# A change to a kernel

A Trainium2 kernel in raw Bass. Each change is traced through the code before it is run; then its result is given, and at the end why.

## The inputs

From the reference program:

~~~python
kernel_name = 'mk_adaln_ffn_d2_seqx_r4_35e4f6'
~~~

The reference program's inputs, by name, type and shape:

~~~text
x: float32 [8, 256, 1024]
itok_B_1_14: int32 [8]
itok_B_1_7: int32 [8]
L0_cond_weight: float32 [16, 1024, 1024]
L0_ffn_gamma: float32 [1024]
L0_ffn_beta: float32 [1024]
L0_ffn_w1: float32 [1024, 1024]
L0_ffn_b1: float32 [1024]
L0_ffn_w3: float32 [1024, 1024]
L0_ffn_b3: float32 [1024]
L1_cond_weight: float32 [1024, 1024]
L1_cond_bias: float32 [1024]
L1_cond_lora_a_weights: float32 [8, 16, 1024]
L1_cond_lora_b_weights: float32 [8, 1024, 16]
L1_cond_scaling_factors: float32 [8]
L1_ffn_W_res: float32 [16, 1024]
L1_ffn_W_pre: float32 [4, 1024]
L1_ffn_W_post: float32 [4, 1024]
L1_ffn_H_res_base: float32 [4, 4]
L1_ffn_H_pre_base: float32 [4]
L1_ffn_H_post_base: float32 [4]
L1_ffn_gate: float32 [1]
L1_ffn_W_branch: float32 [256, 256]
~~~

## The kernel

This version passes the check below. Parts that the changes do not touch are left out, as marked.

~~~python
from contextlib import ExitStack
import concourse.bass as bass
from concourse import mybir
F32 = mybir.dt.float32
F32R = mybir.dt.float32r
BF16 = mybir.dt.bfloat16
I32 = mybir.dt.int32
ALU = mybir.AluOpType
ACT = mybir.ActivationFunctionType
AX = mybir.AxisListType
P = 128
LN_EPS = 1e-5
# ... lines 13 to 18 left out
def adaln_ffn(nc, x_tok, x_tr, cond_w, ids_cond, ids_lora, gamma, beta, w1, b1, w3, b3, base_w, base_w_nat,
              lora_a, lora_bt, lora_b_nat, bias_row, bias_col, scaling, head_w, head_base, gate, branch_w, out):
    NB, _, NTOK, D = x_tok.shape
    KC = D // P
    PAIRS = KC // 2
    S = NTOK * P
    NT = NB * NTOK
    H2 = D // 2
    NA, RANK = lora_bt.shape[0], lora_bt.shape[1]
    NS = 4
    C = D // NS
    NH = head_w.shape[2]
# ... lines 31 to 38 left out
    SEL_BANK = 4
# ... lines 40 to 42 left out
    x1_dram = nc.dram_tensor("x1_scratch", (NT, P, D), F32).ap()
    y_dram = nc.dram_tensor("y_scratch", (NT, P, D), F32).ap()
# ... lines 45 to 47 left out
    def wait(eng, sem, n):
        if isinstance(n, int) and n <= 0:
            return
        eng.wait_ge(sem, n)
    with ExitStack() as ctx:
# ... lines 53 to 55 left out
        stage = [sb_in(part_s, f"stage{i}", [P, D], F32) for i in range(2 * KC)]
# ... lines 57 to 60 left out
        w_hi = [sb_in(part_w, f"w_hi{i}", [P, 2, D], F32R) for i in range(PAIRS)]
        w_lo = [sb_in(part_w, f"w_lo{i}", [P, 2, D], F32R) for i in range(PAIRS)]
        rest = ctx.enter_context(ExitStack())
        def sb(name, shape, dt):
            return sb_in(rest, name, shape, dt)
        def sem(name):
# ... lines 67 to 72 stand in the diff
        xT_hi = sb("xT_hi", [P, KC, S], F32R)
        xT_lo = sb("xT_lo", [P, KC, S], F32R)
        x1n = [sb(f"x1n{t}", [P, D], F32) for t in range(NTOK)]
        y = [sb(f"y{t}", [P, D], F32) for t in range(NTOK)]
        ident = sb("ident", [P, P], F32)
# ... lines 78 to 82 left out
        gate_c = sb("gate_c", [P, 4], F32)
        round_c = sb("round_c", [P, 2], F32)
# ... lines 85 to 87 left out
        x_raw = [sa(f"x_raw{i}", [P, 2, S], F32) for i in range(PAIRS)]
        w1q = sa("w1q", [P, KC, D], BF16)
        w3q = sa("w3q", [P, KC, D], BF16)
        vecs = sa("vecs", [P, 6, D], F32)
        V_GAMMA, V_BETA, V_SW1, V_B1, V_SW3, V_B3 = range(6)
        hbuf = [sa(f"hbuf{t}", [P, D], F32) for t in range(NTOK)]
        gbuf = [sa(f"gbuf{t}", [P, D], F32) for t in range(NTOK)]
        x1buf = [sa(f"x1buf{t}", [P, D], F32) for t in range(NTOK)]
        xres = sa("xres", [P, NTOK, D], F32)
        qT = [sa(f"qT{t}", [P, KC, P], BF16) for t in range(NTOK)]
        bnst = sa("bnst", [P, NTOK, 12], F32)
        lnst = sa("lnst", [P, NTOK, 12], F32)
# ... lines 100 to 105 left out
        estage = sb("estage", [LZ, D + NH], F32)
        es = sb("es", [P, D + NH], F32R)
# ... lines 108 to 149 left out
        vec_ld, bias_ld, ids_ld, ones_set = sem("vec_ld"), sem("bias_ld"), sem("ids_ld"), sem("ones_set")
# ... lines 151 to 153 left out
        st_max, st_inv, st_q, st_T, st_ev = sem("st_max"), sem("st_inv"), sem("st_q"), sem("st_T"), sem("st_ev")
# ... lines 155 to 157 left out
        wld = [sem(f"wld{i}") for i in range(PAIRS)]
        whi_done, wlo_done, l0_pair, l0_evac = sem("whi_done"), sem("wlo_done"), sem("l0_pair"), sem("l0_evac")
        ln_step, ln_sqrt, q1_done, q2_done = sem("ln_step"), sem("ln_sqrt"), sem("q1_done"), sem("q2_done")
        t1_done, e1_done, m1_done, o1_done = sem("t1_done"), sem("e1_done"), sem("m1_done"), sem("o1_done")
# ... lines 162 to 186 left out
        gate_step, gate_exp = sem("gate_step"), sem("gate_exp")
# ... lines 188 to 195 left out
        SK_OPS = 12
        B_ITERS = 12
        @block.sync
        def _(sp):
# ... lines 200 to 205 stand in the diff
                else:
# ... lines 207 to 214 stand in the diff
            def load_stage(m):
                sp.dma_start(stage[m][:, :], (w1, w3)[m // KC][m % KC]).then_inc(st_ld[m], 16)
            def load_nat(c):
                sp.wait_ge(st_T, 2 * (c + 1))
                sp.dma_start(stage[c][:, :], base_w_nat[c]).then_inc(st_ld[c], 16)
# ... lines 220 to 223 left out
            def load_scales(w, v):
                sp.wait_ge(swst, 16 * (w + 1))
                sp.dma_start(vecs[:, v, :], sw_dram[w:w + 1].rearrange("w c p -> w (c p)").to_broadcast([P, D])
                             ).then_inc(swld, 16)
            def load_xres(s):
                wait(sp, x1_done, NTOK * s)
                sp.dma_start(xres[:, :, :], x_tok[bass.ds(s, 1), :, :, :].rearrange("a p t n -> (a p) t n")).then_inc(xr_ld, 16)
            def store_x1(s, t):
# ... lines 232 to 259 stand in the diff
            load_nat(1)
            load_w(2, 1)
            store_scales(1)
            load_nat(2)
            load_nat(3)
            load_w(2, 2)
            load_scales(1, V_SW3)
            load_nat(4)
            load_nat(5)
            load_w(2, 3)
            load_nat(6)
            load_nat(7)
            def step_a(s):
                load_w(s + 1, 0)
                load_w(s + 1, 1)
                store_x1(s - 2, 0)
                load_w(s + 1, 2)
                store_x1(s - 2, 1)
                load_w(s + 1, 3)
                load_xres(s - 1)
            def step_a_base(s):
# ... lines 281 to 283 left out
                load_w(s + 1, 0)
# ... lines 285 to 287 left out
                load_w(s + 1, 1)
                load_base(3)
                load_w(s + 1, 2)
                load_w(s + 1, 3)
# ... lines 292 to 300 left out
            def load_x1n(b, t):
                sp.wait_ge(x1_st[t], b * 16 + 16)
                wait(sp, xt_done, b * 4 + (2 * t - 2))
                sp.dma_start(x1n[t][:, :], x1_dram[bass.ds(NTOK * b + t, 1), :, :].rearrange("a p n -> (a p) n")
                             ).then_inc(x1n_ld[t], 16)
            def load_lora(b):
                a = sp.value_load(ids[0:1, 1, bass.ds(b, 1)], min_val=0, max_val=NA - 1)
                wait(sp, a_lo, b)
                sp.dma_start(a_st[:, :, :], lora_a[bass.ds(a, 1), :, :, :].rearrange("a p c r -> (a p) c r")).then_inc(a_ld, 16)
                wait(sp, e_lo, b)
                for r in (0, 32, 64):
                    sp.dma_start(estage[r:r + RANK, 0:D], lora_bt[bass.ds(a, 1), :, :].rearrange("a r n -> (a r) n")).then_inc(e_ld, 16)
                    sp.dma_start(estage[r:r + RANK, D:D + NH], c_dram[bass.ds(a, 1), :, :].rearrange("a r n -> (a r) n")).then_inc(e_ld, 16)
                    sp.dma_start(e_scale[r:r + RANK, :], scaling[bass.ds(a, 1), :].to_broadcast([RANK, 1])).then_inc(e_ld, 16)
# ... lines 315 to 329 left out
            sp.wait_ge(l0_pair, PAIRS * NB - 1)
# ... lines 331 to 338 left out
            for r in (RANK, 32 + RANK, 64 + RANK):
                sp.dma_start(estage[r:r + 1, 0:D], bias_row).then_inc(b_ld, 16)
                sp.dma_start(estage[r:r + 1, D:D + NH], cb_dram).then_inc(b_ld, 16)
# ... lines 342 to 361 left out
            sp.wait_ge(wlo_done, PAIRS)
# ... lines 363 to 387 left out
        def _(pool):
# ... lines 389 to 392 left out
            def split_lo(pr):
                pool.wait_ge(whi_done, pr + 1)
                nc.gpsimd.tensor_tensor(w_lo[pr][:, :, :], w_raw[pr][:, :, :], w_hi[pr][:, :, :],
                                        ALU.subtract).then_inc(wlo_done, 1)
            def add_b3(s):
                pool.wait_ge(xr_ld, 16 * (s + 1))
                for t in range(NTOK):
                    nc.gpsimd.tensor_tensor(xres[:, t, :], xres[:, t, :], vecs[:, V_B3, :], ALU.add).then_inc(xb3_done, 1)
            pool.wait_ge(bias_ld, 16 * 2)
# ... lines 402 to 414 left out
            pool.wait_ge(l0_pair, PAIRS * NB)
# ... lines 416 to 426 left out
        def _(act):
            def split_hi(pr):
                act.wait_ge(wld[pr], 32 * HALF + 16)
                nc.scalar.activation(w_hi[pr][:, :, :], w_raw[pr][:, :, :], ACT.Copy).then_inc(whi_done, 1)
            def evac_stage(m):
                wq = (w1q, w3q)[m // KC]
# ... lines 433 to 439 stand in the diff
                wait(act, t1_done, 4 * (s - 1) + 2 * t + 2)
                nc.scalar.activation(hbuf[t][:, :].rearrange("p (b n) -> p b n", b=2), PS[:, 2 * t:2 * t + 2, :],
                                     ACT.Copy).then_inc(l0_evac, 1)
            def ln_root(s, t):
                j = NTOK * s + t
                act.wait_ge(ln_step, LN_OPS * j + 4)
                nc.scalar.activation(lnst[:, t, 3:4], lnst[:, t, 2:3], ACT.Sqrt).then_inc(ln_sqrt, 1)
            def quant1(s, t):
                act.wait_ge(ln_step, LN_OPS * (NTOK * s + t + 1))
                nc.scalar.activation(hbuf[t][:, :], hbuf[t][:, :], ACT.Identity, bias=round_c[:, 0:1],
                                     scale=lnst[:, t, 9:10]).then_inc(q1_done, 1)
            def gelu(s, t):
                act.wait_ge(g_pre, NTOK * s + t + 1)
                nc.scalar.activation(gbuf[t][:, :], gbuf[t][:, :], ACT.Gelu).then_inc(g_act, 1)
            def quant2(s, t):
                act.wait_ge(g_step, G_OPS * (NTOK * s + t + 1))
                nc.scalar.activation(gbuf[t][:, :], gbuf[t][:, :], ACT.Identity, bias=round_c[:, 0:1],
                                     scale=q2st[:, t, 2:3]).then_inc(q2_done, 1)
            def evac_T(s, t, which):
                done, ev = (t1_done, e1_done) if which == 1 else (t3_done, e3_done)
                if which == 1:
                    wait(act, m3_done, 4 * (s - 1) + 2 * t + 2)
                else:
                    act.wait_ge(m1_done, 4 * s + 2 * t + 2)
                for h in range(2):
                    act.wait_ge(done, 4 * s + 2 * t + h + 1)
                    nc.scalar.activation(qT[t][:, 4 * h:4 * h + 4, :],
# ... lines 467 to 472 stand in the diff
                    for v, src in ((V_GAMMA, gamma), (V_BETA, beta)):
# ... lines 474 to 505 stand in the diff
            def composites_1():
                act.wait_ge(v_mm, KC)
                nc.scalar.activation(vsb[0:NH, :].rearrange("p (b n) -> p b n", b=2), PS[0:NH, O_BANK:O_BANK + 2, :],
                                     ACT.Copy).then_inc(v_sb, 1)
            def composites_2():
                act.wait_ge(c_mm, 2)
                nc.scalar.activation(csb[:, 0, :], PS[:, O_BANK, 0:NH], ACT.Copy).then_inc(c_sb, 1)
                nc.scalar.activation(csb[0:1, 1, :], PS[0:1, O_BANK, NH:2 * NH], ACT.Copy).then_inc(c_sb, 1)
                act.wait_ge(v_T, 1)
                act.wait_ge(ones_set, 2)
                nc.scalar.activation(av_hi[:, :, VC:VC + NH], PS[:, O_BANK + 1, 0:KC * NH].rearrange("p (c n) -> p c n", c=KC),
                                     ACT.Copy).then_inc(v_hi, 1)
            def evac_xT(b, t):
                for h in range(2):
                    act.wait_ge(xt_done, 4 * b + 2 * t + h + 1)
                    wait(act, l1_done, 4 * (b - 1) + 2 * t + 2)
                    nc.scalar.activation(xT_hi[:, 4 * h:4 * h + 4, t * P:(t + 1) * P],
                                         PS[:, T_BANK + h, :].rearrange("p (c n) -> p c n", c=4), ACT.Copy).then_inc(xh_done, 1)
            def step_a(s):
                if s == 3:
                    composites_1()
                ln_root(s - 1, 0)
                evac_T(s - 2, 0, 3)
                if s == HALF:
                    split_hi(2)
                quant1(s - 1, 0)
                if s == 3:
                    composites_2()
                ln_root(s - 1, 1)
                evac_T(s - 2, 1, 3)
                quant1(s - 1, 1)
                if s == HALF:
                    split_hi(3)
                evac_T(s - 1, 0, 1)
                if s == HALF - 1:
                    split_hi(0)
                evac_T(s - 1, 1, 1)
                gelu(s - 1, 0)
                quant2(s - 1, 0)
# ... lines 545 to 557 left out
            def lora_hi(b):
                act.wait_ge(a_ld, 16 * (b + 1))
                wait(act, ll_done, b)
                nc.scalar.activation(av_hi[:, :, 0:RANK], a_st[:, :, :], ACT.Copy).then_inc(a_hi, 1)
            def stack_hi(b):
                act.wait_ge(e_ld, 16 * 9 * (b + 1))
                wait(act, l1_done, 4 * b)
                wait(act, lg_done, b)
# ... lines 566 to 571 left out
            def evac_y(b, t):
                for h in range(2):
                    act.wait_ge(l1_done, 4 * b + 2 * t + h + 1)
                    wait(act, y_st[t], 16 * b)
# ... lines 576 to 582 left out
            def head_exp(b):
                act.wait_ge(hd_step, HD_OPS * b + 11)
                nc.scalar.activation(hp[:, NTOK * b:NTOK * (b + 1), :, :], sm[:, :, :, :], ACT.Exp).then_inc(hd_exp, 1)
# ... lines 586 to 592 left out
            def evac_xp(b):
                act.wait_ge(xpT_done, b + 1)
                wait(act, br_done, b)
# ... lines 596 to 598 left out
            gelu(NB - 2, 1)
            evac_T(NB - 2, 0, 3)
            quant1(NB - 1, 0)
            quant2(NB - 2, 1)
            evac_T(NB - 2, 1, 3)
            ln_root(NB - 1, 1)
            evac_T(NB - 1, 0, 1)
            quant1(NB - 1, 1)
            gelu(NB - 1, 0)
            evac_T(NB - 1, 1, 1)
            quant2(NB - 1, 0)
            evac_T(NB - 1, 0, 3)
            gelu(NB - 1, 1)
            quant2(NB - 1, 1)
            evac_T(NB - 1, 1, 3)
# ... lines 614 to 634 left out
            def exponentials(g):
                act.wait_ge(sk_step, SK_OPS * g + 2)
                nc.scalar.activation(hres[g][:, :, :, :], skz[:, :, :, :], ACT.Exp, scale=INV_TAU).then_inc(sk_exp, 1)
                act.wait_ge(sk_step, SK_OPS * g + 3)
                nc.scalar.activation(ska[:, 1], ska[:, 0], ACT.Ln).then_inc(sk_exp, 1)
# ... lines 640 to 645 stand in the diff
            exponentials(0)
            for b in range(NB // 2, NB - 1):
                step_b(b)
            step_b(NB - 1, last=True)
            def post_block(n, tile):
                wait(act, pm_done, n - 1)
# ... lines 652 to 654 left out
            def mix_block(k):
                wait(act, pm_done, AHEAD + k - BLK + 1)
# ... lines 657 to 693 left out
        def _(pe):
            pe.wait_ge(id_set, 1)
            def l0(s, pr):
                pe.wait_ge(wld[pr], 32 * s + 32 + (16 if s >= HALF else 0))
                if pr == 0:
                    wait(pe, l0_evac, NTOK * s)
                for c in range(2):
                    for t in range(NTOK):
                        for h in range(2):
                            mm = pe.matmul(PS[:, 2 * t + h, :], x_raw[pr][:, c, t * P:(t + 1) * P],
                                           w_raw[pr][:, c, h * H2:(h + 1) * H2],
                                           start=(pr == 0 and c == 0), stop=(pr == PAIRS - 1 and c == 1))
                mm.then_inc(l0_pair, 1)
# ... lines 707 to 725 stand in the diff
                    pe.wait_ge(xl_done, 2 + h + 1)
                elif t == 1:
                    pe.wait_ge(e1_done if which == 1 else e3_done, 4 * s + h + 1)
                elif which == 1:
                    wait(pe, e3_done, 4 * (s - 1) + 2 + h + 1)
                else:
                    pe.wait_ge(e1_done, 4 * s + 2 + h + 1)
# ... lines 733 to 738 stand in the diff
                    pe.wait_ge(o1_done, 4 * s + 2 + h + 1)
            def transposes(s, t, which):
                q, done, src = (q1_done, t1_done, hbuf) if which == 1 else (q2_done, t3_done, gbuf)
                pe.wait_ge(q, NTOK * s + t + 1)
                for h in range(2):
                    t_bank_free(s, t, which, h)
                    for c in range(4):
                        tr = pe.transpose(PS[:, T_BANK + h, c * P:(c + 1) * P],
                                          src[t][:, (4 * h + c) * P:(4 * h + c + 1) * P], ident[:, :])
                    tr.then_inc(done, 1)
            def product(s, t, which):
                ev, done, wq = (e1_done, m1_done, w1q) if which == 1 else (e3_done, m3_done, w3q)
                pe.wait_ge(ev, 4 * s + 2 * t + 2)
                for h in range(2):
                    o_bank_free(s, t, which, h)
                    for c in range(KC):
                        mm = pe.matmul(PS[:, O_BANK + h, :], qT[t][:, c, :], wq[:, c, h * H2:(h + 1) * H2],
                                       start=(c == 0), stop=(c == KC - 1))
                    mm.then_inc(done, 1)
            for pr in range(PAIRS):
# ... lines 759 to 777 stand in the diff
            def composites_1():
                pe.wait_ge(misc_ld, 5 * 16)
                pe.wait_ge(o1_done, 4 * 2)
                for c in range(KC):
                    pe.wait_ge(st_ld[c], 16 * 2)
                    for h in range(2):
                        mm = pe.matmul(PS[0:NH, O_BANK + h, :], w24[:, c, :], stage[c][:, h * H2:(h + 1) * H2],
                                       start=(c == 0), stop=(c == KC - 1))
                    mm.then_inc(v_mm, 1)
            def composites_2():
                pe.wait_ge(v_sb, 1)
                for c in range(KC):
                    mm = pe.matmul(PS[:, O_BANK, 0:NH], bnat[:, c * P:(c + 1) * P], w24[:, c, :],
                                   start=(c == 0), stop=(c == KC - 1))
                mm.then_inc(c_mm, 1)
                for c in range(KC):
                    mm = pe.matmul(PS[0:1, O_BANK, NH:2 * NH], bcol[:, c:c + 1], w24[:, c, :],
                                   start=(c == 0), stop=(c == KC - 1))
                mm.then_inc(c_mm, 1)
                for c in range(KC):
                    tr = pe.transpose(PS[:, O_BANK + 1, c * NH:(c + 1) * NH], vsb[0:NH, c * P:(c + 1) * P], ident[0:NH, 0:NH])
                tr.then_inc(v_T, 1)
            def step_a(s):
                transposes(s - 2, 0, 3)
                l0(s, 0)
                if s == 3:
                    composites_2()
                    l0(s, 1)
                    pe.wait_ge(c_sb, 2)
                    pe.wait_ge(v_lo, 1)
                product(s - 2, 0, 3)
                transposes(s - 2, 1, 3)
                if s != 3:
                    l0(s, 1)
                product(s - 2, 1, 3)
                transposes(s - 1, 0, 1)
                l0(s, 2)
                product(s - 1, 0, 1)
                transposes(s - 1, 1, 1)
                l0(s, 3)
# ... lines 818 to 822 left out
            def x_transposes(b, t):
                pe.wait_ge(x1n_ld[t], 16 * (b + 1))
                for h in range(2):
                    if t == 0 and isinstance(b, int) and b == 0:
                        pe.wait_ge(e1_done, 4 * (NB - 2) + 2 + h + 1)
# ... lines 828 to 831 left out
                    for c in range(4):
                        tr = pe.transpose(PS[:, T_BANK + h, c * P:(c + 1) * P],
                                          x1n[t][:, (4 * h + c) * P:(4 * h + c + 1) * P], ident[:, :])
                    tr.then_inc(xt_done, 1)
# ... lines 836 to 863 left out
            def heads(b):
                wait(pe, xpl_done, b)
# ... lines 866 to 871 left out
            def branch_transposes(b):
                for t in range(NTOK):
                    pe.wait_ge(xp_step, 8 * b + 7 + t)
                    for c in range(2):
                        tr = pe.transpose(PS[:, LG_BANK, (2 * t + c) * P:(2 * t + c + 1) * P], xp[t][:, c * P:(c + 1) * P],
                                          ident[:, :])
                tr.then_inc(xpT_done, 1)
# ... lines 879 to 908 left out
            pe.wait_ge(wlo_done, PAIRS)
# ... lines 910 to 1012 left out
        def _(dve):
            nc.vector.memset(round_c[:, 0:1], ROUND)
            nc.vector.memset(round_c[:, 1:2], -ROUND).then_inc(ones_set, 1)
            nc.vector.memset(av_hi[:, :, :].bitcast(F32), 0.0)
            nc.vector.memset(av_lo[:, :, :].bitcast(F32), 0.0).then_inc(ones_set, 1)
            def quantise_stage(m):
                for u in (m, m + 1):
                    dve.wait_ge(st_ld[u], 16)
                    nc.vector.tensor_reduce(wsc[:, 0, u:u + 1], stage[u][:, :], AX.X, ALU.max,
                                            apply_absolute_value=True).then_inc(st_max, 1)
                for u in (m, m + 1):
                    dve.wait_ge(st_max, 2 * m + 1 + u - m)
                    nc.vector.tensor_scalar(wsc[:, 1, u:u + 1], wsc[:, 0, u:u + 1], 1.0 / QMAX, Q_FLOOR,
                                            ALU.mult, ALU.max).then_inc(st_max, 1)
                for u in (m, m + 1):
                    dve.wait_ge(st_max, 2 * m + 3 + u - m)
                    nc.vector.reciprocal(wsc[:, 2, u:u + 1], wsc[:, 1, u:u + 1]).then_inc(st_inv, 1)
                for u in (m, m + 1):
                    dve.wait_ge(st_inv, u + 1)
                    nc.vector.tensor_scalar(stage[u][:, :], stage[u][:, :], wsc[:, 2, u:u + 1], ROUND,
                                            ALU.mult, ALU.add).then_inc(st_q, 1)
            def centre(s, t):
                k = LN_OPS * (NTOK * s + t)
                h = hbuf[t]
                dve.wait_ge(l0_evac, NTOK * s + t + 1)
                nc.vector.bn_stats(bnst[:, t, 0:6], h[:, 0:H2]).then_inc(ln_step, 1)
                nc.vector.bn_stats(bnst[:, t, 6:12], h[:, H2:D]).then_inc(ln_step, 1)
                dve.wait_ge(ln_step, k + 2)
                nc.vector.memset(lnst[:, t, 10:11], 0.0)
                nc.vector.bn_aggr(lnst[:, t, 0:2], bnst[:, t, :]).then_inc(ln_step, 1)
                dve.wait_ge(ln_step, k + 3)
                nc.vector.tensor_scalar(lnst[:, t, 2:3], lnst[:, t, 1:2], LN_EPS, None, ALU.add).then_inc(ln_step, 1)
                nc.vector.scalar_tensor_tensor(out=h[:, :], in0=h[:, :], scalar=lnst[:, t, 0:1], in1=vecs[:, V_GAMMA, :],
                                               op0=ALU.subtract, op1=ALU.mult).then_inc(ln_step, 1)
            def normalise(s, t):
                k = LN_OPS * (NTOK * s + t)
                h = hbuf[t]
                dve.wait_ge(ln_sqrt, NTOK * s + t + 1)
                nc.vector.reciprocal(lnst[:, t, 4:5], lnst[:, t, 3:4]).then_inc(ln_step, 1)
                dve.wait_ge(ln_step, k + 6)
                nc.vector.tensor_scalar(lnst[:, t, 5:6], lnst[:, t, 4:5], lnst[:, t, 4:5], lnst[:, t, 2:3],
                                        ALU.mult, ALU.mult).then_inc(ln_step, 1)
                dve.wait_ge(ln_step, k + 7)
                nc.vector.tensor_scalar(lnst[:, t, 5:6], lnst[:, t, 5:6], -0.5, 1.5, ALU.mult, ALU.add).then_inc(ln_step, 1)
                dve.wait_ge(ln_step, k + 8)
                nc.vector.tensor_scalar(lnst[:, t, 6:7], lnst[:, t, 5:6], lnst[:, t, 4:5], None, ALU.mult).then_inc(ln_step, 1)
                dve.wait_ge(ln_step, k + 9)
                nc.vector.scalar_tensor_tensor(out=h[:, :], in0=h[:, :], scalar=lnst[:, t, 6:7], in1=vecs[:, V_BETA, :],
                                               op0=ALU.mult, op1=ALU.add).then_inc(ln_step, 1)
                dve.wait_ge(ln_step, k + 10)
                nc.vector.tensor_reduce(lnst[:, t, 7:8], h[:, :], AX.X, ALU.max, apply_absolute_value=True).then_inc(ln_step, 1)
                dve.wait_ge(ln_step, k + 11)
                nc.vector.tensor_scalar(lnst[:, t, 8:9], lnst[:, t, 7:8], 1.0 / QMAX, Q_FLOOR,
                                        ALU.mult, ALU.max).then_inc(ln_step, 1)
                dve.wait_ge(ln_step, k + 12)
                nc.vector.reciprocal(lnst[:, t, 9:10], lnst[:, t, 8:9]).then_inc(ln_step, 1)
            def layer_norm(s, t):
                centre(s, t)
                normalise(s, t)
            def scale_w1(s, t):
                j = NTOK * s + t
                g = gbuf[t]
                wait(dve, t3_done, 4 * (s - 1) + 2 * t + 2)
                for h in range(2):
                    dve.wait_ge(m1_done, 2 * j + h + 1)
                    nc.vector.scalar_tensor_tensor(out=g[:, h * H2:(h + 1) * H2], in0=PS[:, O_BANK + h, :],
                                                   scalar=lnst[:, t, 8:9], in1=vecs[:, V_SW1, h * H2:(h + 1) * H2],
                                                   op0=ALU.mult, op1=ALU.mult).then_inc(o1_done, 1)
                dve.wait_ge(o1_done, 2 * j + 2)
                nc.vector.tensor_tensor(g[:, :], g[:, :], vecs[:, V_B1, :], ALU.add).then_inc(g_pre, 1)
            def range_w1(s, t):
                j = NTOK * s + t
                g = gbuf[t]
                dve.wait_ge(g_act, j + 1)
                nc.vector.tensor_reduce(q2st[:, t, 0:1], g[:, :], AX.X, ALU.max, apply_absolute_value=True).then_inc(g_step, 1)
                dve.wait_ge(g_step, G_OPS * j + 1)
                nc.vector.tensor_scalar(q2st[:, t, 1:2], q2st[:, t, 0:1], 1.0 / QMAX, Q_FLOOR,
                                        ALU.mult, ALU.max).then_inc(g_step, 1)
                dve.wait_ge(g_step, G_OPS * j + 2)
                nc.vector.reciprocal(q2st[:, t, 2:3], q2st[:, t, 1:2]).then_inc(g_step, 1)
            def finish_w1(s, t):
                scale_w1(s, t)
                range_w1(s, t)
            def finish_w3(s, t):
                j = NTOK * s + t
                wait(dve, x1_st[t], 16 * s)
                for h in range(2):
                    dve.wait_ge(m3_done, 2 * j + h + 1)
                    nc.vector.scalar_tensor_tensor(out=x1buf[t][:, h * H2:(h + 1) * H2], in0=PS[:, O_BANK + h, :],
                                                   scalar=q2st[:, t, 1:2], in1=vecs[:, V_SW3, h * H2:(h + 1) * H2],
                                                   op0=ALU.mult, op1=ALU.mult).then_inc(o3_done, 1)
                dve.wait_ge(o3_done, 2 * j + 2)
                dve.wait_ge(xb3_done, j + 1)
                nc.vector.tensor_tensor(x1buf[t][:, :], x1buf[t][:, :], xres[:, t, :], ALU.add).then_inc(x1_done, 1)
            for m in range(0, KC, 2):
                quantise_stage(m)
            quantise_stage(KC)
# ... lines 1110 to 1131 stand in the diff
                                        av_hi[:, :, VC:VC + NH], ALU.subtract).then_inc(v_lo, 1)
            def lo_xT(b, t):
                for h in range(2):
                    dve.wait_ge(xh_done, 4 * b + 2 * t + h + 1)
                    nc.vector.tensor_tensor(xT_lo[:, 4 * h:4 * h + 4, t * P:(t + 1) * P],
                                            PS[:, T_BANK + h, :].rearrange("p (c n) -> p c n", c=4),
                                            xT_hi[:, 4 * h:4 * h + 4, t * P:(t + 1) * P], ALU.subtract).then_inc(xl_done, 1)
            def step_a(s):
                layer_norm(s - 1, 0)
# ... lines 1141 to 1145 left out
                layer_norm(s - 1, 1)
                finish_w3(s - 2, 1)
                finish_w1(s - 1, 0)
                if s < NB - 1:
                    finish_w1(s - 1, 1)
            for s in range(2, NB):
                step_a(s)
            def lo_stacks(b):
                dve.wait_ge(e_hi, b + 1)
                nc.vector.scalar_tensor_tensor(out=es[32:64, :], in0=estage[32:64, :], scalar=e_scale[32:64, 0:1],
                                               in1=es[32:64, :], op0=ALU.mult, op1=ALU.subtract).then_inc(e_lo, 1)
# ... lines 1157 to 1159 left out
            def softmaxes(b):
# ... lines 1161 to 1167 left out
                nc.vector.tensor_scalar(hd[:, 1, :], hd[:, 0, :], 1.0 / D, RMS_EPS, ALU.mult, ALU.add).then_inc(hd_step, 1)
                n[0] += 1
                dve.wait_ge(hd_sqrt, b + 1)
                link(nc.vector.reciprocal(hd[:, 3, :], hd[:, 2, :]))
# ... lines 1172 to 1176 left out
                for t in range(NTOK):
                    nc.vector.scalar_tensor_tensor(out=hz[:, t, :], in0=PS[:, LG_BANK, t * NH:(t + 1) * NH],
                                                   scalar=hd[:, 5, t:t + 1], in1=hbase[:, :],
                                                   op0=ALU.mult, op1=ALU.add).then_inc(hd_step, 1)
# ... lines 1181 to 1186 left out
                nc.vector.tensor_tensor(sm[:, :, :, :], hl, smr[:, 0, :].rearrange("p (t k i) -> p t k i", t=NTOK, i=1)
                                        .to_broadcast([P, NTOK, 2, NS]), ALU.subtract).then_inc(hd_step, 1)
# ... lines 1189 to 1197 left out
            def gather_first(b):
                wait(dve, xpT_done, b)
                for t in range(NTOK):
                    nc.vector.tensor_scalar(xp[t][:, :], y[t][:, 0:C], hp[:, NTOK * b + t, 0, 0:1], None, ALU.mult).then_inc(xp_step, 1)
            def gather_next(b, r):
                for t in range(NTOK):
                    dve.wait_ge(xp_step, 8 * b + 2 * r + t - 1)
                    nc.vector.scalar_tensor_tensor(out=xp[t][:, :], in0=y[t][:, r * C:(r + 1) * C],
                                                   scalar=hp[:, NTOK * b + t, 0, r:r + 1], in1=xp[t][:, :],
                                                   op0=ALU.mult, op1=ALU.add).then_inc(xp_step, 1)
# ... lines 1208 to 1241 left out
            def sinkhorn_start(g):
# ... lines 1243 to 1263 left out
                for i in range(2):
                    nc.vector.tensor_tensor(kmat[i][:, :, :, :], hr[:, chain[i], :, :], cols(ska[:, 1, chain[i], :], HG),
                                            ALU.mult).then_inc(k_step[i], 1)
                for i in range(2):
                    nc.vector.tensor_tensor(kmat_t[i][:, :, :, :].rearrange("p t j i -> p t i j"), hr[:, chain[i], :, :],
                                            cols(ska[:, 1, chain[i], :], HG), ALU.mult).then_inc(k_step[i], 1)
# ... lines 1270 to 1272 left out
            def half(k, row):
                vec, new = (kb, ka) if row else (ka, kb)
                for i in range(2):
                    v = vec[i][:, :, :]
                    dve.wait_ge(k_step[i], k)
                    nc.vector.tensor_tensor(kprod[i][:, :, :, :], (kmat if row else kmat_t)[i][:, :, :, :], cols(v, HG),
                                            ALU.mult).then_inc(k_step[i], 1)
                for i in range(2):
                    dve.wait_ge(k_step[i], k + 1)
                    nc.vector.tensor_reduce(ksum[i][:, :, :], kprod[i][:, :, :, :], AX.X, ALU.add).then_inc(k_step[i], 1)
                for i in range(2):
                    dve.wait_ge(k_step[i], k + 2)
                    nc.vector.reciprocal(new[i][:, :, :], ksum[i][:, :, :]).then_inc(k_step[i], 1)
# ... lines 1286 to 1289 left out
            def sinkhorn_finish(g):
                k = SK_OPS * g
                hr = hres[g]
                for i in range(2):
                    dve.wait_ge(k_step[i], g * K0 + K_OPS * (SINKHORN - 1) + 3)
                    nc.vector.tensor_tensor(kprod[i][:, :, :, :], kmat[i][:, :, :, :], cols(kb[i][:, :, :], HG),
                                            ALU.mult).then_inc(k_step[i], 1)
                for i in range(2):
                    dve.wait_ge(k_step[i], (g + 1) * K0)
                    nc.vector.tensor_tensor(hr[:, chain[i], :, :], kprod[i][:, :, :, :], rows(ka[i][:, :, :], HG),
                                            ALU.mult).then_inc(sk_step, 1)
                dve.wait_ge(sk_step, k + 10)
                sk_link(nc.vector.tensor_scalar(hr[:, :, :, :], hr[:, :, :, :], gate_c[:, 2:3], None, ALU.mult), k + 11)
                diag = hr[:, :, :, :].rearrange("p t i j -> p t (i j)")[:, :, 0:NR:NS + 1]
                nc.vector.tensor_scalar(diag, diag, gate_c[:, 3:4], None, ALU.add).then_inc(sk_step, 1)
# ... lines 1305 to 1323 left out
            def pick(g):
# ... lines 1325 to 1327 left out
                src = PS[:, SEL_BANK + 2 * g:SEL_BANK + 2 * g + 2, 0:2 * w]
                for j in range(2):
                    ins = nc.vector.tensor_tensor(hsr[:, :, j, :, :], src[:, :, j * w:(j + 1) * w].rearrange("p b (m r) -> p b m r", r=NS),
                                                  mask_r[:, :].rearrange("p (a m r) -> p a m r", a=1, m=1).to_broadcast([P, 2, GROUP * NS, NS]),
                                                  ALU.mult)
# ... lines 1333 to 1335 left out
                    dve.wait_ge(blk_done, GROUP)
                nc.vector.tensor_reduce(hs[:, :, :, :], hsr[:, :, :, :, :].rearrange("p b j (t q) r -> p (b j) t q r", q=NS),
                                        AX.X, ALU.add).then_inc(hs_step, 1)
            step_b(0, first=True)
            nc.vector.tensor_reduce(mask[:, :], ident[:, :].rearrange("p (t q) -> p t q", q=NS), AX.X, ALU.max).then_inc(mask_set, 1)
# ... lines 1341 to 1346 stand in the diff
            step_b(NB - 1, last=True, sink=True)
            iterations(0, NB // 2 * B_ITERS, SINKHORN - 1 - NB // 2 * B_ITERS)
            sinkhorn_finish(0)
            sinkhorn_start(1)
            gather_next(NB - 1, 3)
# ... lines 1352 to 1357 left out
            def last_block(i):
                nc.vector.tensor_tensor(last_blk(i)[:, :, :, :],
                                        mask[:, :].rearrange("p (a t o) -> p a t o", a=1, o=1).to_broadcast([P, NS, TQ, NS]),
                                        hs[:, :, i, :].rearrange("p j (o q) -> p j o q", o=1).to_broadcast([P, NS, TQ, NS]), ALU.mult).then_inc(nblk_done, 1)
            def last_add(i):
                dve.wait_ge(fm_done, i + 1)
                nc.vector.tensor_tensor(nr[i][:, :, :].rearrange("p (b j) c -> p b (j c)", b=2),
                                        PS[:, 2 * (i % 2):2 * (i % 2) + 2, :],
                                        nr[i][:, :, :].rearrange("p (b j) c -> p b (j c)", b=2), ALU.add).then_inc(f_add, 1)
# ... lines 1367 to 1376 left out
def kernel(**inputs):
# ... lines 1378 to 1380 left out
    I = {k: np.asarray(v) for k, v in inputs.items()}
# ... lines 1382 to 1388 left out
    bias = I["L1_cond_bias"]
# ... lines 1390 to 1425 left out
~~~

## The check

Each version is built for the chip and then run in the instruction-level simulator with its race detector on. The run must end, and the outputs must be finite and agree with the reference within bounds. A version can fail by a data race, a semaphore race, a deadlock, NaN or inf, wrong values, a read of memory that it has not written, or a refusal by the build. The simulator fills memory that was never written with NaN and refuses most reads of bytes that still belong to an earlier tile. The race detector takes semaphore waits and drains, with what follows from them, as order. Queue order serves between TensorE's matmuls and transposes, except in the row-tile case below; on another engine it does not order a compute instruction's write after an earlier compute instruction's read, whatever the distance. It also counts as data races, when nothing orders them, two engines on one PSUM bank and 32-partition quadrant, reads included; two matmuls from different row tiles of one tiling mode into one bank and quadrant; and two Pool instructions in which different Q7 cores both read or both write the same 16 partitions, the cores being counted from each operand's start partition. A wait on an engine's compute instruction covers its earlier compute instructions. Most reads of SBUF or PSUM bytes last written under another tensor's name are refused, padding included.

## Change 1, to the kernel above

~~~diff
--- before.py
+++ after.py
@@ -67,6 +67,9 @@
             return ctx.enter_context(nc.semaphore(name))
         PS = ctx.enter_context(nc.psum_tensor("PS", [P, 8, H2], F32))
         T_BANK, O_BANK, LL_BANK, LG_BANK = 4, 6, 6, 7
+        BOTH = KC + 4
+        def stage_bank(m):
+            return O_BANK if m < BOTH and m % 2 else T_BANK
         part_r = ctx.enter_context(ExitStack())
         w_raw = [sb_in(part_r, f"w_raw{i}", [P, 2, D], F32) for i in range(PAIRS)]
         part_r.close()
@@ -200,6 +203,12 @@
             sp.dma_start(ids[0:1, 0, :], ids_cond).then_inc(ids_ld, 16)
             sp.dma_start(ids[0:1, 1, :], ids_lora).then_inc(ids_ld, 16)
             def load_w(s, pr):
+                load_w_only(s, pr)
+                load_x(s, pr)
+            def load_x(s, pr):
+                xs = x_tr[s:s + 1, :, 2 * pr:2 * pr + 2, :].rearrange("a p c n -> (a p) c n")
+                sp.dma_start(x_raw[pr][:, :, :], xs).then_inc(wld[pr], 16)
+            def load_w_only(s, pr):
                 a = sp.value_load(ids[0:1, 0, bass.ds(s, 1)], min_val=0, max_val=cond_w.shape[0] - 1)
                 if s == HALF:
                     sp.wait_ge(wlo_done, pr + 1)
@@ -207,8 +216,6 @@
                     wait(sp, l0_pair, (s - 1) * PAIRS + pr + 1)
                 src = cond_w[bass.ds(a, 1), :, 2 * pr:2 * pr + 2, :].rearrange("a p c n -> (a p) c n")
                 sp.dma_start(w_raw[pr][:, :, :], src).then_inc(wld[pr], 16)
-                xs = x_tr[s:s + 1, :, 2 * pr:2 * pr + 2, :].rearrange("a p c n -> (a p) c n")
-                sp.dma_start(x_raw[pr][:, :, :], xs).then_inc(wld[pr], 16)
             def load_base(pr):
                 sp.wait_ge(l0_pair, (HALF - 1) * PAIRS + pr + 1)
                 sp.dma_start(w_raw[pr][:, :, :], base_w[:, 2 * pr:2 * pr + 2, :]).then_inc(wld[pr], 16)
@@ -232,28 +239,29 @@
                 sp.wait_ge(x1_done, NTOK * s + t + 1)
                 sp.dma_start(x1_dram[bass.ds(NTOK * s + t, 1), :, :].rearrange("a p n -> (a p) n"),
                              x1buf[t][:, :]).then_inc(x1_st[t], 16)
+            load_x(0, 0)
             load_stage(0)
+            sp.wait_ge(ids_ld, 32)
+            load_w_only(0, 0)
             load_stage(1)
-            sp.wait_ge(ids_ld, 32)
-            for pr in range(PAIRS):
+            for pr in range(1, PAIRS):
                 load_w(0, pr)
-                if pr < PAIRS - 1:
-                    load_stage(2 * pr + 2)
-                    load_stage(2 * pr + 3)
+                load_stage(2 * pr)
+                load_stage(2 * pr + 1)
+            load_w(1, 0)
             load_stage(KC)
             load_stage(KC + 1)
-            load_w(1, 0)
+            load_w(1, 1)
             load_stage(KC + 2)
             load_stage(KC + 3)
-            load_w(1, 1)
             store_scales(0)
+            load_scales(0, V_SW1)
+            load_w(1, 2)
             load_stage(KC + 4)
             load_stage(KC + 5)
-            load_w(1, 2)
-            load_scales(0, V_SW1)
+            load_w(1, 3)
             load_stage(KC + 6)
             load_stage(KC + 7)
-            load_w(1, 3)
             load_xres(0)
             load_w(2, 0)
             load_nat(0)
@@ -433,7 +441,7 @@
                 for h in range(2):
                     act.wait_ge(st_T, 2 * m + h + 1)
                     nc.scalar.activation(wq[:, 4 * h:4 * h + 4, (m % KC) * P:(m % KC + 1) * P],
-                                         PS[:, T_BANK + h, :].rearrange("p (c n) -> p c n", c=4),
+                                         PS[:, stage_bank(m) + h, :].rearrange("p (c n) -> p c n", c=4),
                                          ACT.Identity, bias=round_c[:, 1:2]).then_inc(st_ev, 1)
             def evac_l0(s, t):
                 act.wait_ge(l0_pair, PAIRS * (s + 1))
@@ -467,6 +475,7 @@
                                          PS[:, T_BANK + h, :].rearrange("p (c n) -> p c n", c=4),
                                          ACT.Identity, bias=round_c[:, 1:2]).then_inc(ev, 1)
             act.wait_ge(ones_set, 1)
+            nc.scalar.activation(lnst[:, 0, 11:12], round_c[:, 0:1], ACT.Identity, bias=round_c[:, 1:2])
             for m in range(KC):
                 evac_stage(m)
                 if m == 3:
@@ -474,32 +483,31 @@
                         act.dma_start(vecs[:, v, :], src.to_broadcast([P, D])).then_inc(vec_ld, 16)
                     act.dma_start(hbase[:, :], head_base.to_broadcast([P, NH])).then_inc(misc_ld, 16)
                     act.dma_start(gate_c[:, 0:1], gate.to_broadcast([P, 1])).then_inc(misc_ld, 16)
+                if m == 5:
+                    for v, src in ((V_B1, b1), (V_B3, b3)):
+                        act.dma_start(vecs[:, v, :], src.to_broadcast([P, D])).then_inc(bias_ld, 16)
             evac_l0(0, 0)
             evac_l0(0, 1)
-            for v, src in ((V_B1, b1), (V_B3, b3)):
-                act.dma_start(vecs[:, v, :], src.to_broadcast([P, D])).then_inc(bias_ld, 16)
-            ln_root(0, 0)
             evac_stage(KC)
             evac_stage(KC + 1)
-            quant1(0, 0)
+            ln_root(0, 0)
+            ln_root(0, 1)
             evac_stage(KC + 2)
             evac_stage(KC + 3)
-            ln_root(0, 1)
+            quant1(0, 0)
             evac_T(0, 0, 1)
             quant1(0, 1)
+            gelu(0, 0)
+            evac_T(0, 1, 1)
+            quant2(0, 0)
             evac_stage(KC + 4)
             evac_stage(KC + 5)
-            evac_T(0, 1, 1)
-            gelu(0, 0)
-            quant2(0, 0)
             gelu(0, 1)
             quant2(0, 1)
             evac_l0(1, 0)
             evac_l0(1, 1)
             evac_stage(KC + 6)
             evac_stage(KC + 7)
-            act.wait_ge(gate_step, 1)
-            nc.scalar.activation(gate_c[:, 2:3], gate_c[:, 1:2], ACT.Exp).then_inc(gate_exp, 1)
             act.dma_start(w24[:, :, :], head_w).then_inc(misc_ld, 16)
             act.dma_start(bcol[:, :], bias_col).then_inc(misc_ld, 16)
             act.dma_start(bnat[:, :], lora_b_nat).then_inc(misc_ld, 16)
@@ -640,6 +648,8 @@
                 act.wait_ge(sk_step, SK_OPS * g + 6)
                 nc.scalar.activation(hres[g][:, :, :, :], hres[g][:, :, :, :], ACT.Exp).then_inc(sk_exp, 1)
             step_b(0, first=True)
+            act.wait_ge(gate_step, 1)
+            nc.scalar.activation(gate_c[:, 2:3], gate_c[:, 1:2], ACT.Exp).then_inc(gate_exp, 1)
             selectors()
             for b in range(1, NB // 2):
                 step_b(b)
@@ -707,19 +717,19 @@
             def stage_T(m):
                 pe.wait_ge(st_q, m + 1)
                 for h in range(2):
-                    if m == KC + 4:
-                        pe.wait_ge(e1_done, h + 1)
-                    elif m == KC + 6:
+                    if m < BOTH:
+                        wait(pe, st_ev, 2 * (m - 2) + h + 1)
+                    elif m == BOTH:
                         pe.wait_ge(e1_done, 2 + h + 1)
                     else:
-                        wait(pe, st_ev, 2 * (m - 1) + h + 1)
+                        pe.wait_ge(st_ev, 2 * (m - 1) + h + 1)
                     for c in range(4):
-                        tr = pe.transpose(PS[:, T_BANK + h, c * P:(c + 1) * P],
+                        tr = pe.transpose(PS[:, stage_bank(m) + h, c * P:(c + 1) * P],
                                           stage[m][:, (4 * h + c) * P:(4 * h + c + 1) * P], ident[:, :])
                     tr.then_inc(st_T, 1)
             def t_bank_free(s, t, which, h):
-                if which == 1 and s == 0:
-                    pe.wait_ge(st_ev, 2 * (KC + 3 + 2 * t) + h + 1)
+                if which == 1 and s == 0 and t == 0:
+                    pe.wait_ge(st_ev, 2 * (BOTH - 2) + h + 1)
                 elif which == 3 and s == 0 and t == 0:
                     pe.wait_ge(st_ev, 2 * (KC + 7) + h + 1)
                 elif which == 3 and s == NB - 2 and t == 0:
@@ -733,6 +743,8 @@
             def o_bank_free(s, t, which, h):
                 if t == 1:
                     pe.wait_ge(o1_done if which == 1 else o3_done, 4 * s + h + 1)
+                elif which == 1 and s == 0:
+                    pe.wait_ge(st_ev, 2 * (BOTH - 1) + h + 1)
                 elif which == 1:
                     wait(pe, o3_done, 4 * (s - 1) + 2 + h + 1)
                 else:
@@ -759,19 +771,19 @@
                 l0(0, pr)
                 stage_T(2 * pr)
                 stage_T(2 * pr + 1)
-            l0(1, 0)
             stage_T(KC)
             stage_T(KC + 1)
-            l0(1, 1)
+            l0(1, 0)
             stage_T(KC + 2)
             stage_T(KC + 3)
             transposes(0, 0, 1)
             product(0, 0, 1)
+            l0(1, 1)
+            transposes(0, 1, 1)
+            product(0, 1, 1)
             l0(1, 2)
             stage_T(KC + 4)
             stage_T(KC + 5)
-            transposes(0, 1, 1)
-            product(0, 1, 1)
             l0(1, 3)
             stage_T(KC + 6)
             stage_T(KC + 7)
@@ -1110,22 +1122,24 @@
             quantise_stage(KC + 2)
             dve.wait_ge(vec_ld, 16 * 2)
             layer_norm(0, 0)
+            layer_norm(0, 1)
             quantise_stage(KC + 4)
-            layer_norm(0, 1)
-            quantise_stage(KC + 6)
             dve.wait_ge(bias_ld, 16 * 2)
             dve.wait_ge(swld, 16)
-            finish_w1(0, 0)
+            scale_w1(0, 0)
+            range_w1(0, 0)
+            quantise_stage(KC + 6)
             finish_w1(0, 1)
             dve.wait_ge(misc_ld, 2 * 16)
             nc.vector.tensor_scalar(gate_c[:, 1:2], gate_c[:, 0:1], -1.0, None, ALU.mult).then_inc(gate_step, 1)
-            dve.wait_ge(gate_exp, 1)
-            nc.vector.tensor_scalar(gate_c[:, 1:2], gate_c[:, 2:3], 1.0, None, ALU.add).then_inc(gate_step, 1)
-            dve.wait_ge(gate_step, 2)
-            nc.vector.reciprocal(gate_c[:, 2:3], gate_c[:, 1:2]).then_inc(gate_step, 1)
-            dve.wait_ge(gate_step, 3)
-            nc.vector.tensor_scalar(gate_c[:, 3:4], gate_c[:, 2:3], -1.0, 1.0, ALU.mult, ALU.add).then_inc(gate_step, 1)
-            dve.wait_ge(gate_step, 4)
+            def gate_rest():
+                dve.wait_ge(gate_exp, 1)
+                nc.vector.tensor_scalar(gate_c[:, 1:2], gate_c[:, 2:3], 1.0, None, ALU.add).then_inc(gate_step, 1)
+                dve.wait_ge(gate_step, 2)
+                nc.vector.reciprocal(gate_c[:, 2:3], gate_c[:, 1:2]).then_inc(gate_step, 1)
+                dve.wait_ge(gate_step, 3)
+                nc.vector.tensor_scalar(gate_c[:, 3:4], gate_c[:, 2:3], -1.0, 1.0, ALU.mult, ALU.add).then_inc(gate_step, 1)
+                dve.wait_ge(gate_step, 4)
             def composites():
                 dve.wait_ge(v_hi, 1)
                 nc.vector.tensor_tensor(av_lo[:, :, VC:VC + NH], PS[:, O_BANK + 1, 0:KC * NH].rearrange("p (c n) -> p c n", c=KC),
@@ -1341,6 +1355,7 @@
             nc.vector.tensor_reduce(mask_r[:, :], ident[:, :].rearrange("p (t q) -> p q t", q=NS), AX.X, ALU.max).then_inc(mask_set, 1)
             for b in range(1, NB // 2):
                 step_b(b)
+            gate_rest()
             sinkhorn_start(0)
             for b in range(NB // 2, NB - 1):
                 step_b(b, sink=True)
~~~

### Trace

1. Hunks in order.
 - `stage_bank(m)`, `BOTH = KC + 4`: PSUM banks 4/5 or 6/7 for weight stages.
 - SP: `load_w` split into `load_w_only` and `load_x`; `wld[pr]`, `x_raw`, `w_raw`.
 - SP: start order of `load_stage`, `load_w`, `store_scales`, `load_scales` changes.
 - ACT `evac_stage` reads `stage_bank(m)+h`.
 - ACT: new activation into `lnst[:, 0, 11:12]`.
 - ACT: V_B1/V_B3 DMAs (`bias_ld`) moved to m == 5; prologue reordered; `act.wait_ge(gate_step, 1)` and the gate Exp removed from in front of three `misc_ld` DMAs.
 - ACT: gate wait and Exp put after `step_b(0, first=True)`.
 - PE: `stage_T`, `t_bank_free`, `o_bank_free` waits; prologue reordered.
 - DVE: prologue reordered; gate tail becomes `gate_rest()`, called before `sinkhorn_start(0)`.

2. Sizes: PAIRS is 4 and KC is 8 (KC 8 also follows from `h` 2 by `c` 4). BOTH = 12. `stage` has 16 separate buffers. Stages 0, 2, ..., 10 use banks 4/5; 1, 3, ..., 11 use 6/7; 12 to 15 use 4/5.

3. Is a bank overwritten before evacuation? `stage_T(m)` for m < 12 waits `st_ev >= 2*(m-2)+h+1`. m=0, 1: no wait. m=2: 1 and 2, stage 0 evacuated from 4/5. m=11: 19 and 20, stage 9 out of 6/7. `transposes(0,0,1)` waits 2*10+h+1 = 21, 22, which is stage 10, last user of 4/5. `product(0,0,1)` waits 2*11+h+1 = 23, 24, stage 11, last user of 6/7. Closed by those counts.

4. Next users. `transposes(0,1,1)` no longer meets the first branch and takes `elif t == 1`, e1_done 1, 2. `product(0,1,1)` waits o1_done 1, 2. `stage_T(12)` waits e1_done 3, 4, both halves of `evac_T(0,1,1)`. `stage_T(13)` waits st_ev 25, 26; 14 waits 27, 28; 15 waits 29, 30. `transposes(0,0,3)` waits 31, 32. Every bank is free before its next writer.

5. `wld[0]`: `load_x(0,0)` gives 16 and `load_w_only(0,0)` gives 16; `l0(0,0)` waits 32. The next increment, `load_w(1,0)`, waits `l0_pair >= 1`. Stages loaded are 0, 1, then 2 to 7 in the loop, then 8 to 15: each once. `value_load` still follows `ids_ld` 32. Sound.

6. Does SP stall? `load_w(1,1)` waits l0_pair 2; `l0(0,1)` needs stages 0 and 1, already issued. `load_scales(0)` waits swst 16 from `store_scales(0)`; stages 0 to 7 are loaded by then. The inner lines of `store_scales` are left out. `load_w(1,3)` waits 4, satisfied after the PE's first loop, whose loads were all issued. `load_w(2,0)` waits 5: `l0(1,0)` comes after stages 8, 9 and l0_evac 2. No cycle.

7. ACT against DVE. `ln_root(0,0)` needs ln_step 4; DVE `normalise(0,0)` needs ln_sqrt 1. LN_OPS counts to 13: `ln_root(0,1)` needs 17, reached after `layer_norm(0,0)` with no further ACT work. `quant1` needs 13, then 26. `gelu(0,0)` needs `product(0,0,1)`, which needs `evac_T(0,0,1)`, earlier on ACT. `evac_T(0,1,1)` needs q1_done 2, done before. `quant2(0,0)` needs `range_w1(0,0)`, directly after `scale_w1`. `gelu(0,1)` sits after stages 12, 13, which DVE quantised before. `evac_l0(1,0)` needs l0_pair 8, which PE reaches after `stage_T(13)` and st_ev 26. Live.

8. The new activation reads `round_c` columns 0 and 1 after `ones_set` 1; the increment is on the second memset and covers the first. It writes lnst column 11 of 12; printed users stop at column 10. An SBUF operand of [P, 1] with Identity is legal. Nothing collides.

9. `bias_ld`: two DMAs, waits of 32 on Pool and DVE, nothing else printed raises it. `swld`: DVE waits 16. The second raise, `load_scales(1, V_SW3)`, follows `load_w(2,2)`, which waits l0_pair 7. `l0(1,2)` comes after `product(0,1,1)`, whose o1_done wait follows DVE's swld wait. Ordered.

10. `misc_ld` has five DMAs, all issued by ACT: hbase and gate at m == 3, then w24, bcol, bnat. DVE waits `misc_ld >= 2 * 16` before reading `gate_c[:, 0:1]`. Can w24's increments meet that wait? Before the change ACT ran `act.wait_ge(gate_step, 1)` in front of w24, and gate_step 1 is raised by the DVE instruction after the wait. That edge is gone from this place.

11. Is there another edge? ACT's last waits before w24 are `quant2(0,1)` on g_step 6, `evac_l0(1,*)` on l0_pair 8, and stages 14, 15 on st_T 32. g_step 6 is the last operation of `finish_w1(0,1)`, one position before DVE's misc_ld wait. st_T 32 needs st_q 16, from `quantise_stage(KC + 6)`, still earlier. None follows the DVE wait. Nor does ACT wait on `misc_ld` itself before issuing w24 in the printed lines.

12. So DVE may stand at `misc_ld >= 32` with hbase landed, gate partly landed, and w24, bcol or bnat raising the same semaphore. The Trainium skill's DMA page (DMA: Bandwidth & Descriptors) says completions are not FIFO per issuing engine, and two DMAs in flight on one semaphore can fill each other's count. The ACT queue therefore supplies no order. The value 32 no longer proves that gate_c column 0 landed.

13. The moved gate arithmetic: Exp waits gate_step 1 and raises gate_exp; `gate_rest` waits gate_exp, then gate_step 2, 3, 4. ACT reaches Exp after `step_b(0)`, while DVE calls `gate_rest` only after `step_b(NB//2 - 1)`; the gate multiply comes earlier on DVE. No cycle, and `sinkhorn_finish` reads columns 2 and 3 later.

14. Weighing: bank reuse, liveness and new operands close. The open place is `misc_ld`: w24's increment is unordered with DVE's wait for 32. In likely timing the gate load has landed long before, so values would be right, but the missing order holds on every schedule and a detector that follows waits should report it. The accompanying possible read of gate_c too early is the same fault, met through the semaphore. The forecast is a semaphore race.

Verdict before the run: it fails with a semaphore race (chance of passing: 14 in 100).

### Result

The version passed the check. It also gave the right result on a Trainium2 chip.

## Why change 1 passed

A near version deadlocked:

~~~text
DeadlockException: Deadlock detected!
simulate(): machine quiescent with 41 timeline(s) still parked — deadlock:
  core 0 I-1134: parked on SemWait { wait: SyncWait { sync_type: semaphore, id: 164, ant_name: Some("xr_ld"), wait_mode: sem_ge_imm, wait_value: Some(32), wait_reg: None }, receive_overhead_ns: 35 }
  core 0 I-1244: parked on SemWait { wait: SyncWait { sync_type: semaphore, id: 149, ant_name: Some("ln_step"), wait_mode: sem_ge_imm, wait_value: Some(17), wait_reg: None }, receive_overhead_ns: 8 }
[cut]
~~~

From that version to this one:

~~~diff
--- before.py
+++ after.py
@@ -1122,8 +1122,6 @@
             quantise_stage(KC + 2)
             dve.wait_ge(vec_ld, 16 * 2)
-            centre(0, 0)
-            centre(0, 1)
-            normalise(0, 0)
-            normalise(0, 1)
+            layer_norm(0, 0)
+            layer_norm(0, 1)
             quantise_stage(KC + 4)
             dve.wait_ge(bias_ld, 16 * 2)
~~~

The place closest to breaking is the LayerNorm order on DVE. `ln_step` is one counter for both tiles, and `k = LN_OPS * (NTOK * s + t)` assumes that tile 0 is complete before tile 1 starts. `centre` raises it 5 times and `normalise` 8 times, 13 in all. `layer_norm(0, 0)` then `layer_norm(0, 1)` keeps that order: tile 1 starts at 13, its wait `k + 2` is 15 and is met by its own two `bn_stats`, and ACT's `ln_root(0, 1)` gets its 17.

The near version ran both `centre` calls first. Tile 0 left 5, tile 1's two `bn_stats` made 7, and DVE stood at 15 for ever. The message shows `ln_step` parked at 17, the wait of `ln_root(0, 1)`. `xr_ld` at 32 fits Pool's `add_b3(1)`, likely a consequence. DVE's own entry is likely in the cut part. The deciding rule, a shared counter with positional thresholds, comes from the code.

The reused `misc_ld` also holds. ACT issues `gate_c[:, 0:1]` at `m == 3` and the two `bias_ld` loads at `m == 5`. DVE waits `bias_ld` 32 before the work whose `g_step` 6 lets ACT's `quant2(0, 1)` run, and w24 follows that. How the detector credits this is not printed.

The trace in hindsight. Steps 11 and 12 went wrong. Step 11 looked for an edge leaving DVE's `misc_ld` wait ("None follows the DVE wait") and for a wait by ACT on `misc_ld` itself. It never asked whether another wait had already shown the count complete when w24 was issued. Step 12 then concluded that "The value 32 no longer proves that gate_c column 0 landed".

The DMA page's early-fill warning concerns two DMAs in flight together. The same page makes each semaphore increment strongly ordered after every earlier write of its SDMA engine, across queues. These 128-partition loads should each use 16 engines, so `bias_ld` 32 implies that the earlier hbase and gate loads, with their increments, have landed. `dve.wait_ge(bias_ld, 16 * 2)`, the `g_step` chain and `quant2(0, 1)` put w24 after that. Step 14's "holds on every schedule" was therefore unfounded, and the passing version has no such fault shown.

Step 7 counted `ln_step` correctly with 13, 17 and 26, and closed the risk that broke the near version. Bank counts in steps 3 and 4 recount correctly.

To carry over. When a later DMA reuses a semaphore, check whether the earlier increments are already proved complete before it is issued, for example through a later load on the same queue and engines, before calling the wait ambiguous. When work on two tiles that share a positional counter is reordered, recount every threshold.
